# A change to a kernel

A Trainium2 kernel in raw Bass. Each change is traced through the code before it is run; then its result is given, and at the end why.

## The kernel

This version passes the check below. Parts that the changes do not touch are left out, as marked.

~~~python
import math
from contextlib import ExitStack
import concourse.bass as bass
from concourse import mybir
def gated_xattn_moe_kernel(
    nc: bass.Bass,
    x: bass.AP,
    ctx_t: bass.AP,
    g_xattn: bass.AP,
    g_ffn: bass.AP,
    wq: bass.AP,
    bq: bass.AP,
    wkv: bass.AP,
    bkv: bass.AP,
    wp: bass.AP,
    bp: bass.AP,
    wg_t: bass.AP,
    w_up: bass.AP,
    w_down: bass.AP,
    out: bass.AP,
):
    f32, bf16, i16 = mybir.dt.float32, mybir.dt.bfloat16, mybir.dt.int16
    ALU, ACT, AX = mybir.AluOpType, mybir.ActivationFunctionType, mybir.AxisListType
    P = 128
    NTOK, D = x.shape
    DC = D // P
    NKEY = ctx_t.shape[2]
    H, HD = 16, 32
    HG = P // HD
    NG = H // HG
    T = (NTOK + P - 1) // P
    TAIL = NTOK - (T - 1) * P
    KT = (NKEY + P - 1) // P
    KPAD = KT * P
    E = wg_t.shape[2]
    EX = w_up.shape[0]
    INTER = w_up.shape[2] // (2 * DC)
    IC = w_down.shape[2] // D
    IW = [min(P, INTER - P * c) for c in range(IC)]
    EG, TOPG, TOPK = 4, 2, 4
    LN_EPS = 1e-5
    QSCALE = 1.0 / math.sqrt(HD)
    LOG255 = math.log(255.0)
    BANK = 512
    BANK_SPANS = lambda banks: [(a * BANK, min(b * BANK, NKEY) - a * BANK) for a, b in zip(banks, banks[1:])]
    MAX_SPANS, MAX_BANK = BANK_SPANS([0, 2, 3, 5, 6]), [0, 2]
    EXP_SPANS, EXP_BANK = BANK_SPANS([0, 2, 4, 6]), [3, 5]
    NM, NE, OUT_BANK = len(MAX_SPANS), len(EXP_SPANS), 7
    ctx = ExitStack()
    with ctx:
        def sb(name, shape, dt):
            return ctx.enter_context(nc.sbuf_tensor(name, shape, dt))
        def sem(name):
            return ctx.enter_context(nc.semaphore(name))
        key_parts = nc.dram_tensor("key_parts", [KPAD, H * P], bf16, kind="Internal").ap()
        arena_a = sb("arena_a", [P, DC * KPAD], f32)
        arena_b = sb("arena_b", [P, 4608], f32)
        x_sb = sb("x_sb", [P, T, D], f32)
        w_qkv = sb("w_qkv", [P, 3, DC, D], f32)
        bias_rows = sb("bias_rows", [P, 3, D], f32)
        bv_col = sb("bv_col", [P, NG], f32)
        xt = sb("xt", [P, T * D], f32)
        q_t = sb("q_t", [P, H, T * P], bf16)
        v_q = sb("v_q", [P, KT, D], bf16)
# ... lines 65 to 67 left out
        proj_r = sb("proj_r", [P, 2, D], f32)
        parts = sb("parts", [P, 2, H, HG, HD], bf16)
        ident = sb("ident", [P, P], f32)
        gates = sb("gates", [P, 2], f32)
# ... lines 72 to 89 left out
        score = sb("score", [P, T, E], f32)
        tok = sb("tok", [P, T], f32)
        grp = sb("grp", [P, T, EG], f32)
        grp_rank = sb("grp_rank", [P, T, EG], f32)
        rank = sb("rank", [P, T, E], f32)
        weight = sb("weight", [P, T, EX], f32)
        before = sb("before", [P, E, E], f32)
        before_g = sb("before_g", [P, EG, EG], f32)
        ps = ctx.enter_context(nc.psum_tensor("ps", [P, 8, BANK], f32))
        ps_flat = ps[:, :, :].rearrange("p b n -> p (b n)")
        ctx_sb = arena_a[:, :].rearrange("p (k n) -> p k n", k=DC)
        def bf_view(a, cols):
            return arena_a[:, a:a + cols // 2].bitcast(bf16)
# ... lines 103 to 105 left out
        p_bf = [bf_view(half * (4 + i), KPAD) for i in range(2)]
        p_t = [bf_view(half * (6 + i), KPAD).rearrange("p (c q) -> p c q", q=P) for i in range(2)]
        UPC, DNC = 2 * DC * INTER, IC * D
        up_sb = [arena_a[:, i * (UPC + DNC):i * (UPC + DNC) + UPC].rearrange("p (w k n) -> p w k n", w=2, k=DC)
                 for i in range(2)]
        down_sb = [arena_a[:, i * (UPC + DNC) + UPC:(i + 1) * (UPC + DNC)].rearrange("p (c n) -> p c n", c=IC)
                   for i in range(2)]
        xn = arena_b[:, 0:T * D].rearrange("p (t d) -> p t d", t=T)
        v_f = arena_b[:, 0:KPAD]
        v_i = arena_b[:, KPAD:KPAD + half].bitcast(i16)
# ... lines 116 to 120 left out
        x2_t = q_f32[:, DC * T * P:2 * DC * T * P].rearrange("p (k q) -> p k q", k=DC)
        y_sb = v_q[:, :, :].rearrange("p c d -> p (c d)").bitcast(f32)[:, 0:T * D].rearrange("p (t d) -> p t d", t=T)
        wp_sb = w_qkv[:, 0, :, :]
        h_act = proj_f
        h_mul = proj_d
        h_t = proj_r
        rank_tmp = arena_b[:, 0:T * E * E].rearrange("p (t e f) -> p t e f", t=T, e=E)
        rank_eq = arena_b[:, T * E * E:2 * T * E * E].rearrange("p (t e f) -> p t e f", t=T, e=E)
        s_x, s_wq, s_wk, s_wv, s_wp, s_small = map(sem, ["x_in", "wq_in", "wk_in", "wv_in", "wp_in", "small_in"])
        s_ctx = sem("ctx_in")
        s_pad = sem("pads_zeroed")
# ... lines 132 to 135 left out
        s_tr = sem("transposes_done")
# ... lines 137 to 142 left out
        s_mid = sem("middle_part_ready")
        s_parts = sem("low_part_ready")
# ... lines 145 to 161 left out
        s_av = sem("head_output_done")
# ... lines 163 to 169 left out
        s_lg = sem("logits_done")
        s_lgc = sem("logits_centred")
        s_sc = sem("score_exps_done")
        s_w = sem("routing_weights_ready")
        s_up_in = [sem("up_weights_in_0"), sem("up_weights_in_1")]
        s_dn_in = [sem("down_weights_in_0"), sem("down_weights_in_1")]
        s_h = sem("up_products_done")
        s_silu = sem("silu_done")
        s_hm = sem("hidden_ready")
        s_htr = sem("hidden_transposes_done")
        s_ht = sem("hidden_transposed_copied")
        s_y = sem("down_product_done")
        s_ya = sem("expert_added")
        s_store = sem("output_ready")
        s_done = sem("output_stored")
        s_dve = sem("dve_chain")
        s_act = sem("act_chain")
        s_pool = sem("pool_chain")
        s_sp = sem("sp_waits_passed")
        NP = T + KT
        def spread(a, shape):
            return a.unsqueeze(2).to_broadcast(shape)
        NTILE = H * T
        UN = 2 * T
        BODIES = NTILE // UN
        EB = EX // 2
        block = ctx.enter_context(nc.Block())
        @block.sync
        def _(sp):
            sp.wait_ge(s_pad, 1)
            sp.dma_start(x_sb[:, 0:T - 1, :], x[0:(T - 1) * P, :].rearrange("(t p) d -> p t d", p=P)).then_inc(s_x, 16)
            sp.dma_start(x_sb[0:TAIL, T - 1, :], x[(T - 1) * P:NTOK, :]).then_inc(s_x, 16)
            sp.dma_start(w_qkv[:, 0, :, :], wq.rearrange("(k p) n -> p k n", p=P)).then_inc(s_wq, 16)
            sp.dma_start(bias_rows[:, 0, :], bq.unsqueeze(0).to_broadcast([P, D])).then_inc(s_small, 16)
            sp.dma_start(bias_rows[:, 1, :], bkv[0:D].unsqueeze(0).to_broadcast([P, D])).then_inc(s_small, 16)
            sp.dma_start(bias_rows[:, 2, :], bp.unsqueeze(0).to_broadcast([P, D])).then_inc(s_small, 16)
            sp.dma_start(gates[:, 0:1], g_xattn.unsqueeze(0).to_broadcast([P, 1])).then_inc(s_small, 16)
# ... lines 207 to 229 left out
            def wait_tile(sem_, value):
                sp.wait_ge(sem_, value)
                sp.sem_inc(s_sp, 1)
# ... lines 233 to 235 left out
            def transpose_p(n, k):
                wait_tile(s_conv, n - 1)
                if not isinstance(n, int) or n >= 4:
                    wait_tile(s_av, n - 3)
                sp.dma_start_transpose(p_t[k % 2], p_bf[k % 2]).then_inc(s_pt[k % 2], 16)
            def tiles(i, first, last):
                for k in range(UN):
                    n = i * UN + k
                    if not first or k >= 2:
                        transpose_p(n, k)
                    if k == 2:
                        if not first:
                            wait_tile(s_qb, NE * (i * UN))
                        load_keys(i * 2 + 1, 1)
                    if k == T + 2 and not last:
                        wait_tile(s_qb, NE * (i * UN + T))
                        load_keys(i * 2 + 2, 0)
# ... lines 253 to 258 left out
            tiles(BODIES - 1, False, True)
            for k in range(2):
                transpose_p(NTILE + k, k)
            def load_expert(e, slot):
                sp.dma_start(arena_a[:, slot * (UPC + DNC):slot * (UPC + DNC) + UPC].unsqueeze(1),
                             w_up[bass.ds(e, 1)].rearrange("e p n -> p e n")).then_inc(s_up_in[slot], 16)
                sp.dma_start(arena_a[:, slot * (UPC + DNC) + UPC:(slot + 1) * (UPC + DNC)].unsqueeze(1),
                             w_down[bass.ds(e, 1)].rearrange("e p n -> p e n")).then_inc(s_dn_in[slot], 16)
            sp.wait_ge(s_av, NTILE)
            load_expert(0, 0)
            load_expert(1, 1)
            with sp.Fori(1, EB) as b:
                for slot in range(2):
                    sp.wait_ge(s_y, (b * 2 + slot - 1) * T)
                    load_expert(b * 2 + slot, slot)
            for t in range(T):
                rows = P if t < T - 1 else TAIL
                sp.wait_ge(s_store, t + 1)
                sp.dma_start(out[t * P:t * P + rows, :], y_sb[0:rows, t, :]).then_inc(s_done, 16)
            sp.wait_ge(s_done, 16 * T)
        @block.tensor
        def _(pe):
            mm = nc.tensor.matmul
            def transpose_tokens(src, done, ready, wait_count, copied, base):
                for t in range(T):
                    pe.wait_ge(ready, wait_count(t))
# ... lines 285 to 307 left out
            NV = (NKEY + BANK - 1) // BANK
# ... lines 309 to 347 left out
            def before_tile(i, k, d):
                return (i, k - d) if k >= d else (i - 1, k - d + UN)
# ... lines 350 to 387 left out
            transpose_tokens(xn, s_tr, s_xn, lambda t: T + t + 1, s_xt, T)
            pe.wait_ge(s_xt, 2 * T)
            for t in range(T):
                for k in range(DC):
                    last = mm(ps[:, 4, t * E:(t + 1) * E], x2_t[:, k, t * P:(t + 1) * P], wg_sb[:, k, :],
                              start=(k == 0), stop=(k == DC - 1))
            last.then_inc(s_lg, 1)
            def up(b, slot, t, u):
                for w in range(2):
                    for k in range(DC):
                        last = mm(ps[:, 2 * (t % 2) + w, 0:INTER], x2_t[:, k, t * P:(t + 1) * P],
                                  up_sb[slot][:, w, k, :], start=(k == 0), stop=(k == DC - 1))
                last.then_inc(s_h, 1)
            def down(b, slot, t, u):
                pe.wait_ge(s_hm, u + 1)
                for c in range(IC):
                    last = nc.tensor.transpose(ps[0:IW[c], 4, c * P:(c + 1) * P],
                                               h_mul[:, u_par(t, slot), c * P:c * P + IW[c]], ident[:, :])
                last.then_inc(s_htr, 1)
                pe.wait_ge(s_ht, u + 1)
                for c in range(IC):
                    last = mm(ps[:, 6 + u_par(t, slot), :], h_t[0:IW[c], u_par(t, slot), c * P:(c + 1) * P],
                              down_sb[slot][0:IW[c], c, :], start=(c == 0), stop=(c == IC - 1))
                last.then_inc(s_y, 1)
            def u_par(t, slot):
                return (slot * T + t) % 2
            def experts(b, first):
                for slot in range(2):
                    pe.wait_ge(s_up_in[slot], 16 * (b + 1))
                    pe.wait_ge(s_dn_in[slot], 16 * (b + 1))
                    for t in range(T):
                        u = (b * 2 + slot) * T + t
                        if not (first and slot == 0 and t == 0):
                            pe.wait_ge(s_hm, u)
                        up(b, slot, t, u)
                        down(b, slot, t, u)
            pe.wait_ge(s_lgc, 1)
            experts(0, True)
            with pe.Fori(1, EB) as b:
                experts(b, False)
        @block.scalar
        def _(act):
            chain = [0]
            def link(ins):
                chain[0] += 1
                ins.then_inc(s_act, 1)
                act.wait_ge(s_act, chain[0])
            act.wait_ge(s_var, 1)
            nc.scalar.activation(std[:, :], std[:, :], ACT.Sqrt).then_inc(s_std, 1)
            def copy_transposed(done, count, copied, dst, scale=None):
                for t in range(T):
                    act.wait_ge(done, count + t + 1)
                    src = ps[:, t % 2, :].rearrange("p (k q) -> p k q", k=DC)
                    if scale is None:
                        last = nc.scalar.copy(dst[:, :, t * P:(t + 1) * P], src)
                    else:
                        for k in range(DC):
                            last = nc.scalar.activation(dst[:, k, t * P:(t + 1) * P], src[:, k, :], ACT.Copy,
                                                        scale=scale[:, k:k + 1])
                    last.then_inc(copied, 1)
# ... lines 448 to 461 left out
            NV = (NKEY + BANK - 1) // BANK
# ... lines 463 to 489 left out
            def tiles(i, first):
                for k in range(UN):
                    n = i * UN + k
                    exps(i, n, k)
                    if k >= 3:
                        keep_output(i, n - 3, k - 3)
                    elif not first:
                        keep_output(i - 1, n - 3, k - 3 + UN)
# ... lines 498 to 503 left out
            copy_transposed(s_otr, 0, s_ot, attn_t, v_step)
            act.wait_ge(s_var, 2)
            nc.scalar.activation(std[:, :], std[:, :], ACT.Sqrt).then_inc(s_std, 1)
            copy_transposed(s_tr, T, s_xt, x2_t)
            act.wait_ge(s_lgc, 1)
            nc.scalar.activation(score[:, :, :], logit[:, :, :], ACT.Exp).then_inc(s_sc, 1)
            def hidden(u, k):
                act.wait_ge(s_h, u + 1)
                nc.scalar.activation(h_act[:, k % 2, 0:INTER], ps[:, 2 * (k % T % 2), 0:INTER], ACT.Silu
                                     ).then_inc(s_silu, 1)
                act.wait_ge(s_htr, u + 1)
                for c in range(IC):
                    last = nc.scalar.copy(h_t[0:IW[c], k % 2, c * P:(c + 1) * P], ps[0:IW[c], 4, c * P:(c + 1) * P])
                last.then_inc(s_ht, 1)
            with act.Fori(0, EB) as b:
                for k in range(2 * T):
                    hidden(b * 2 * T + k, k)
        @block.vector
        def _(dve):
            v = nc.vector
            chain = [0]
            def link(ins):
                chain[0] += 1
                ins.then_inc(s_dve, 1)
                dve.wait_ge(s_dve, chain[0])
# ... lines 529 to 576 left out
            NV = (NKEY + BANK - 1) // BANK
# ... lines 578 to 611 left out
            def tiles(i, first, base):
                for k in range(UN):
                    n = i * UN + k
                    if k >= 2:
                        to_bf16(i, n, k - 2)
                    elif not first:
                        to_bf16(i - 1, n, k - 2 + UN)
                    maximum(i, n, k, base)
# ... lines 620 to 651 left out
            link(v.tensor_reduce(grp[:, :, :], score[:, :, :].rearrange("p t (g e) -> p t g e", g=EG), AX.X, ALU.max))
            def ranks(dst, a, n, mask, tmp, eq):
                shape = [P, T, n, n]
                other, own = a.unsqueeze(2).to_broadcast(shape), a.unsqueeze(3).to_broadcast(shape)
                v.tensor_tensor(tmp, other, own, ALU.is_gt)
                link(v.tensor_tensor(eq, other, own, ALU.is_equal))
                link(v.tensor_tensor(eq, eq, mask.unsqueeze(1).to_broadcast(shape), ALU.mult))
                link(v.tensor_tensor(tmp, tmp, eq, ALU.add))
                link(v.tensor_reduce(dst, tmp, AX.X, ALU.add))
            dve.wait_ge(s_tr, 2 * T)
            small = lambda a: arena_b[:, a:a + T * EG * EG].rearrange("p (t e f) -> p t e f", t=T, e=EG)
            dve.wait_ge(s_pool, 4)
            ranks(grp_rank[:, :, :], grp[:, :, :], EG, before_g[:, :, :], small(0), small(T * EG * EG))
            link(v.tensor_scalar(grp[:, :, :], grp_rank[:, :, :], TOPG - 0.5, None, ALU.is_lt))
            link(v.tensor_scalar(grp_rank[:, :, :], grp[:, :, :], -1.0, None, ALU.add))
            by_group = lambda a: a.rearrange("p t (g e) -> p t g e", g=EG)
# ... lines 668 to 670 left out
            link(v.tensor_tensor(by_group(logit[:, :, :]), by_group(logit[:, :, :]),
                                 grp_rank[:, :, :].unsqueeze(3).to_broadcast(gs), ALU.add))
            ranks(rank[:, :, :], logit[:, :, :], E, before[:, :, :], rank_tmp, rank_eq)
            link(v.tensor_scalar(rank[:, :, :], rank[:, :, :], TOPK - 0.5, None, ALU.is_lt))
            v.memset(weight[:, :, E:EX], 1.0)
            link(v.tensor_tensor(weight[:, :, 0:E], rank[:, :, :], score[:, :, :], ALU.mult))
            v.memset(y_sb[:, :, :], 0.0).then_inc(s_ya, 1)
            def expert_tile(b, k):
                slot, t = divmod(k, T)
                u = b * 2 * T + k
                dve.wait_ge(s_silu, u + 1)
                v.tensor_tensor(h_mul[:, k % 2, 0:INTER], ps[:, 2 * (t % 2) + 1, 0:INTER], h_act[:, k % 2, 0:INTER],
                                ALU.mult).then_inc(s_hm, 1)
                dve.wait_ge(s_y, u + 1)
                dve.wait_ge(s_ya, u + 1)
                v.scalar_tensor_tensor(y_sb[:, t, :], ps[:, 6 + k % 2, :], weight[:, t, bass.ds(b * 2 + slot, 1)],
                                       y_sb[:, t, :], ALU.mult, ALU.add).then_inc(s_ya, 1)
            with dve.Fori(0, EB) as b:
                for k in range(2 * T):
                    expert_tile(b, k)
            dve.wait_ge(s_ya, EX * T + 1)
            for t in range(T):
                v.scalar_tensor_tensor(y_sb[:, t, :], y_sb[:, t, :], gates[:, 1:2], x_sb[:, t, :],
                                       ALU.mult, ALU.add).then_inc(s_store, 1)
        @block.gpsimd
        def _(pool):
            p = nc.gpsimd
            p.memset(x_sb[:, T - 1, :], 0.0).then_inc(s_pad, 1)
            p.memset(ctx_sb[:, :, NKEY:KPAD], 0.0).then_inc(s_pool, 1)
            p.memset(ident[:, :], 0.0).then_inc(s_pool, 1)
            pool.wait_ge(s_pool, 2)
            p.affine_select(out=ident[:, :], in_=ident[:, :], compare_op=ALU.not_equal, fill=1.0, base=0,
                            pattern=[[-1, P]], channel_multiplier=1).then_inc(s_ident, 1)
            p.memset(before[:, :, :], 1.0).then_inc(s_pool, 1)
            pool.wait_ge(s_pool, 3)
            p.affine_select(out=before[:, :, :], in_=before[:, :, :], compare_op=ALU.is_gt, fill=0.0, base=0,
                            pattern=[[1, E], [-1, E]], channel_multiplier=0).then_inc(s_pool, 1)
            p.memset(before_g[:, :, :], 1.0).then_inc(s_ident, 1)
            pool.wait_ge(s_ident, 2)
            p.affine_select(out=before_g[:, :, :], in_=before_g[:, :, :], compare_op=ALU.is_gt, fill=0.0, base=0,
                            pattern=[[1, EG], [-1, EG]], channel_multiplier=0).then_inc(s_pool, 1)
            for kt in range(KT):
                j = T + kt
                b = j % 2
                heads = lambda a: a.rearrange("p (h d) -> p h d", h=H)
                pool.wait_ge(s_kd, kt + 1)
                pool.wait_ge(s_hi, kt + 1)
                p.tensor_tensor(heads(proj_r[:, b, :]), heads(proj_d[:, b, :]), parts[:, b, :, 0, :],
                                ALU.subtract).then_inc(s_rest, 1)
                pool.wait_ge(s_rest, kt + 1)
                pool.wait_ge(s_mid, kt + 1)
                p.tensor_tensor(parts[:, b, :, 2, :], heads(proj_r[:, b, :]), parts[:, b, :, 1, :],
                                ALU.subtract).then_inc(s_parts, 1)
def kernel(**inputs):
    import numpy as _np
    import concourse.bacc as _bacc
    from concourse import mybir as _mybir
    from concourse.bass_utils import run_bass_kernel_spmd as _run
    P = 128
    a = {k: _np.asarray(v) for k, v in inputs.items()}
    x, ctx = a["x"], a["ctx_2048"]
    D = x.shape[-1]
    DC = D // P
    w1, w3, w2 = a["L0_ffn_W1"], a["L0_ffn_W3"], a["L0_ffn_W2"]
    E, I = w1.shape[:2]
    s1 = a["L0_ffn_Ws1"].reshape(-1, I, D)
    s3 = a["L0_ffn_Ws3"].reshape(-1, I, D)
    s2 = a["L0_ffn_Ws2"].reshape(D, -1, I).transpose(1, 0, 2)
    IC = (I + P - 1) // P
    def up(w):
        return w.reshape(-1, I, DC, P).transpose(0, 3, 2, 1)
    def down(w):
        full = _np.zeros((w.shape[0], IC * P, D), w.dtype)
        full[:, :I] = w.transpose(0, 2, 1)
        return full.reshape(-1, IC, P, D).transpose(0, 2, 1, 3)
    ups = _np.stack([_np.concatenate([up(w1), up(s1)]), _np.concatenate([up(w3), up(s3)])], axis=2)
    downs = _np.concatenate([down(w2), down(s2)])
    laid = {
        "x": x.reshape(-1, D),
        "ctx_t": ctx.reshape(-1, DC, P).transpose(2, 1, 0),
        "g_xattn": a["g_xattn"],
        "g_ffn": a["g_ffn"],
        "wq": a["L0_xattn_Wq"],
        "bq": a["L0_xattn_bq"],
        "wkv": a["L0_xattn_Wkv"],
        "bkv": a["L0_xattn_bkv"],
        "wp": a["L0_xattn_Wp"],
        "bp": a["L0_xattn_bp"],
        "wg_t": a["L0_ffn_Wg"].reshape(E, DC, P).transpose(2, 1, 0),
        "w_up": ups.reshape(ups.shape[0], P, -1),
        "w_down": downs.reshape(downs.shape[0], P, -1),
    }
    laid = {k: _np.ascontiguousarray(v) for k, v in laid.items()}
    nc = _bacc.Bacc("TRN2", target_bir_lowering=False, num_devices=1)
    args = [nc.dram_tensor(f"in_{k}", v.shape, _mybir.dt.from_np(v.dtype), kind="ExternalInput").ap()
            for k, v in laid.items()]
    args.append(nc.dram_tensor("out_0", laid["x"].shape, _mybir.dt.float32, kind="ExternalOutput").ap())
    gated_xattn_moe_kernel(nc, *args)
    r = _run(nc, [{f"in_{k}": v for k, v in laid.items()}], core_ids=[0])
    return r.results[0]["out_0"].reshape(x.shape)
~~~

## The check

Each version is built for the chip and then run in the instruction-level simulator with its race detector on. The run must end, and the outputs must be finite and agree with the reference within bounds. A version can fail by a data race, a semaphore race, a deadlock, NaN or inf, wrong values, a read of memory that it has not written, or a refusal by the build. The simulator fills memory that was never written with NaN and refuses most reads of bytes that still belong to an earlier tile.

## Change 1, to the kernel above

~~~diff
--- before.py
+++ after.py
@@ -38,6 +38,9 @@
     IC = w_down.shape[2] // D
     IW = [min(P, INTER - P * c) for c in range(IC)]
     EG, TOPG, TOPK = 4, 2, 4
+    SHARED = EX - E
+    MAXT = (NTOK * TOPK - E) // P + E + 1
+    MINT = NTOK * TOPK // P
     LN_EPS = 1e-5
     QSCALE = 1.0 / math.sqrt(HD)
     LOG255 = math.log(255.0)
@@ -53,6 +56,8 @@
         def sem(name):
             return ctx.enter_context(nc.semaphore(name))
         key_parts = nc.dram_tensor("key_parts", [KPAD, H * P], bf16, kind="Internal").ap()
+        expert_in = nc.dram_tensor("expert_in", [(MAXT + 1) * P, D], f32, kind="Internal").ap()
+        expert_out = nc.dram_tensor("expert_out", [(MAXT + 1) * P, D], f32, kind="Internal").ap()
         arena_a = sb("arena_a", [P, DC * KPAD], f32)
         arena_b = sb("arena_b", [P, 4608], f32)
         x_sb = sb("x_sb", [P, T, D], f32)
@@ -92,7 +97,29 @@
         grp = sb("grp", [P, T, EG], f32)
         grp_rank = sb("grp_rank", [P, T, EG], f32)
         rank = sb("rank", [P, T, E], f32)
-        weight = sb("weight", [P, T, EX], f32)
+        sel = sb("sel", [P, T, E], f32)
+        sel_before = sb("sel_before", [P, T, E], f32)
+        sel_total = sb("sel_total", [P, E], f32)
+        slot_of = sb("slot_of", [P, T, E], f32)
+        slot_j = sb("slot_j", [P, TOPK, T], f32)
+        slot_i = sb("slot_i", [P, TOPK, T], mybir.dt.int32)
+        weight_j = sb("weight_j", [P, TOPK, T], f32)
+        valid = sb("valid", [P, 1], f32)
+        count = sb("count", [P, E], f32)
+        thresholds = sb("thresholds", [P, T - 1], f32)
+        tiles_of = sb("tiles_of", [P, E], f32)
+        first_tile = sb("first_tile", [P, E], f32)
+        end_tile = sb("end_tile", [P, E], f32)
+        tile_no = sb("tile_no", [P, MAXT], f32)
+        tile_expert = sb("tile_expert", [P, MAXT], f32)
+        tile_tmp = sb("tile_tmp", [P, MAXT], f32)
+        n_pairs = sb("n_pairs", [P, 2], mybir.dt.int32)
+        weight_col = sb("weight_col", [P, MAXT], mybir.dt.int32)
+        weight_need = sb("weight_need", [P, MAXT], mybir.dt.int32)
+        end_step = sb("end_step", [P, E], mybir.dt.int32)
+        iota_i = sb("iota_i", [P, MAXT], mybir.dt.int32)
+        upper = sb("upper", [P, P], f32)
+        ones = sb("ones", [P, P], f32)
         before = sb("before", [P, E, E], f32)
         before_g = sb("before_g", [P, EG, EG], f32)
         ps = ctx.enter_context(nc.psum_tensor("ps", [P, 8, BANK], f32))
@@ -106,10 +133,10 @@
         p_bf = [bf_view(half * (4 + i), KPAD) for i in range(2)]
         p_t = [bf_view(half * (6 + i), KPAD).rearrange("p (c q) -> p c q", q=P) for i in range(2)]
         UPC, DNC = 2 * DC * INTER, IC * D
-        up_sb = [arena_a[:, i * (UPC + DNC):i * (UPC + DNC) + UPC].rearrange("p (w k n) -> p w k n", w=2, k=DC)
-                 for i in range(2)]
-        down_sb = [arena_a[:, i * (UPC + DNC) + UPC:(i + 1) * (UPC + DNC)].rearrange("p (c n) -> p c n", c=IC)
-                   for i in range(2)]
+        SLOT = UPC + DNC
+        x_rows = xt[:, 0:2 * D].rearrange("p (b d) -> p b d", b=2)
+        xe_t = xt[:, 2 * D:4 * D].rearrange("p (b k q) -> p b k q", b=2, k=DC)
+        y_rows = xt[:, 4 * D:6 * D].rearrange("p (b d) -> p b d", b=2)
         xn = arena_b[:, 0:T * D].rearrange("p (t d) -> p t d", t=T)
         v_f = arena_b[:, 0:KPAD]
         v_i = arena_b[:, KPAD:KPAD + half].bitcast(i16)
@@ -124,8 +151,16 @@
         h_act = proj_f
         h_mul = proj_d
         h_t = proj_r
-        rank_tmp = arena_b[:, 0:T * E * E].rearrange("p (t e f) -> p t e f", t=T, e=E)
-        rank_eq = arena_b[:, T * E * E:2 * T * E * E].rearrange("p (t e f) -> p t e f", t=T, e=E)
+        v_q32 = v_q[:, :, :].rearrange("p c d -> p (c d)").bitcast(f32)
+        rank_tmp = arena_a[:, 2 * SLOT:2 * SLOT + T * E * E].rearrange("p (t e f) -> p t e f", t=T, e=E)
+        rank_eq = v_q32[:, T * D:T * D + T * E * E].rearrange("p (t e f) -> p t e f", t=T, e=E)
+        part_words = parts[:, :, :, :, :].rearrange("p b h g d -> p (b h g d)").bitcast(f32)
+        past = part_words[:, 0:MAXT * E].rearrange("p (s e) -> p s e", e=E)
+        prefix = part_words[:, MAXT * E:(MAXT + E) * E].rearrange("p (e f) -> p e f", f=E)
+        over = part_words[:, (MAXT + E) * E:(MAXT + E + T - 1) * E].rearrange("p (e t) -> p e t", e=E)
+        pick = part_words[:, (MAXT + E + T - 1) * E:(MAXT + E + 2 * T - 1) * E].rearrange("p (t e) -> p t e", e=E)
+        NGATHER = 8
+        gathered = arena_b[:, 0:NGATHER * D].rearrange("p (b d) -> p b d", b=NGATHER)
         s_x, s_wq, s_wk, s_wv, s_wp, s_small = map(sem, ["x_in", "wq_in", "wk_in", "wv_in", "wp_in", "small_in"])
         s_ctx = sem("ctx_in")
         s_pad = sem("pads_zeroed")
@@ -170,29 +205,43 @@
         s_lg = sem("logits_done")
         s_lgc = sem("logits_centred")
         s_sc = sem("score_exps_done")
-        s_w = sem("routing_weights_ready")
-        s_up_in = [sem("up_weights_in_0"), sem("up_weights_in_1")]
-        s_dn_in = [sem("down_weights_in_0"), sem("down_weights_in_1")]
+        s_sel = sem("selection_ready")
+        s_pos = sem("positions_done")
+        s_slots = sem("slots_ready")
+        s_zero = sem("zeros_ready")
+        s_xz = sem("expert_in_zeroed")
+        s_scat = [sem(f"tokens_scattered_{j}") for j in range(TOPK)]
+        s_win = [sem("weights_in_0"), sem("weights_in_1")]
+        s_wready = sem("expert_weights_ready")
+        s_xr = [sem("expert_rows_in_0"), sem("expert_rows_in_1")]
+        s_xtr = sem("expert_rows_transposes_done")
+        s_xec = sem("expert_rows_transposed_copied")
         s_h = sem("up_products_done")
         s_silu = sem("silu_done")
         s_hm = sem("hidden_ready")
         s_htr = sem("hidden_transposes_done")
         s_ht = sem("hidden_transposed_copied")
         s_y = sem("down_product_done")
-        s_ya = sem("expert_added")
+        s_ya = sem("down_product_read")
+        s_ys = [sem("expert_rows_out_0"), sem("expert_rows_out_1")]
+        s_all_out = sem("all_expert_rows_out")
+        s_gat = [sem(f"outputs_gathered_{b}") for b in range(NGATHER)]
+        s_comb = sem("output_combined")
         s_store = sem("output_ready")
         s_done = sem("output_stored")
         s_dve = sem("dve_chain")
         s_act = sem("act_chain")
         s_pool = sem("pool_chain")
         s_sp = sem("sp_waits_passed")
+        def rows_in(s, q):
+            return 16 * (s // 2 + 1) if isinstance(s, int) else (s - q) * 8 + 16
         NP = T + KT
         def spread(a, shape):
             return a.unsqueeze(2).to_broadcast(shape)
         NTILE = H * T
         UN = 2 * T
         BODIES = NTILE // UN
-        EB = EX // 2
+        SU = SHARED * T
         block = ctx.enter_context(nc.Block())
         @block.sync
         def _(sp):
@@ -259,18 +308,29 @@
             tiles(BODIES - 1, False, True)
             for k in range(2):
                 transpose_p(NTILE + k, k)
-            def load_expert(e, slot):
-                sp.dma_start(arena_a[:, slot * (UPC + DNC):slot * (UPC + DNC) + UPC].unsqueeze(1),
-                             w_up[bass.ds(e, 1)].rearrange("e p n -> p e n")).then_inc(s_up_in[slot], 16)
-                sp.dma_start(arena_a[:, slot * (UPC + DNC) + UPC:(slot + 1) * (UPC + DNC)].unsqueeze(1),
-                             w_down[bass.ds(e, 1)].rearrange("e p n -> p e n")).then_inc(s_dn_in[slot], 16)
+            def load_weights(n):
+                slot = n % 2
+                sp.dma_start(arena_a[:, slot * SLOT:slot * SLOT + UPC], w_up[n]).then_inc(s_win[slot], 16)
+                sp.dma_start(arena_a[:, slot * SLOT + UPC:(slot + 1) * SLOT], w_down[n]).then_inc(s_win[slot], 16)
             sp.wait_ge(s_av, NTILE)
-            load_expert(0, 0)
-            load_expert(1, 1)
-            with sp.Fori(1, EB) as b:
-                for slot in range(2):
-                    sp.wait_ge(s_y, (b * 2 + slot - 1) * T)
-                    load_expert(b * 2 + slot, slot)
+            def weights_ready(n):
+                sp.wait_ge(s_win[n % 2], 32 * (n // 2 + 1))
+                sp.sem_inc(s_wready, 1)
+            load_weights(0)
+            load_weights(1)
+            weights_ready(0)
+            for n in range(2, EX):
+                weights_ready(n - 1)
+                if n - 2 < SHARED:
+                    sp.wait_ge(s_y, T * (n - 1))
+                else:
+                    if n - 2 == SHARED:
+                        sp.wait_ge(s_slots, 1)
+                    e = n - 2 - SHARED
+                    sp.wait_ge(s_y, sp.value_load(end_step[0:1, e:e + 1], min_val=1, max_val=SU + MAXT))
+                    sp.sem_inc(s_sp, 1)
+                load_weights(n)
+            weights_ready(EX - 1)
             for t in range(T):
                 rows = P if t < T - 1 else TAIL
                 sp.wait_ge(s_store, t + 1)
@@ -392,39 +452,85 @@
                     last = mm(ps[:, 4, t * E:(t + 1) * E], x2_t[:, k, t * P:(t + 1) * P], wg_sb[:, k, :],
                               start=(k == 0), stop=(k == DC - 1))
             last.then_inc(s_lg, 1)
-            def up(b, slot, t, u):
-                for w in range(2):
-                    for k in range(DC):
-                        last = mm(ps[:, 2 * (t % 2) + w, 0:INTER], x2_t[:, k, t * P:(t + 1) * P],
-                                  up_sb[slot][:, w, k, :], start=(k == 0), stop=(k == DC - 1))
-                last.then_inc(s_h, 1)
-            def down(b, slot, t, u):
+            pe.wait_ge(s_sel, 1)
+            flat = lambda a: a.rearrange("p t e -> p (t e)")
+            mm(ps[:, 5, 0:T * E], upper[:, :], flat(sel[:, :, :]), start=True, stop=False)
+            mm(ps[:, 5, 0:T * E], ones[:, :], flat(sel_before[:, :, :]), start=False, stop=True)
+            mm(ps[:, 6, 0:E], ones[:, :], sel_total[:, :], start=True, stop=True).then_inc(s_pos, 1)
+            def up(src, col, q, w):
+                for k in range(DC):
+                    last = mm(ps[:, 1 + 2 * q + w, 0:INTER], src(k),
+                              arena_a[:, bass.ds(col + (w * DC + k) * INTER, INTER)],
+                              start=(k == 0), stop=(k == DC - 1))
+                return last
+            def transpose_hidden(u, q):
                 pe.wait_ge(s_hm, u + 1)
+                if not isinstance(u, int) or u >= 1:
+                    pe.wait_ge(s_ht, u)
                 for c in range(IC):
-                    last = nc.tensor.transpose(ps[0:IW[c], 4, c * P:(c + 1) * P],
-                                               h_mul[:, u_par(t, slot), c * P:c * P + IW[c]], ident[:, :])
+                    last = nc.tensor.transpose(ps[0:IW[c], 5, c * P:(c + 1) * P],
+                                               h_mul[:, q, c * P:c * P + IW[c]], ident[:, :])
                 last.then_inc(s_htr, 1)
+            def down(u, col, q):
                 pe.wait_ge(s_ht, u + 1)
+                if not isinstance(u, int) or u >= 2:
+                    pe.wait_ge(s_ya, u - 1)
                 for c in range(IC):
-                    last = mm(ps[:, 6 + u_par(t, slot), :], h_t[0:IW[c], u_par(t, slot), c * P:(c + 1) * P],
-                              down_sb[slot][0:IW[c], c, :], start=(c == 0), stop=(c == IC - 1))
+                    last = mm(ps[:, 6 + q, :], h_t[0:IW[c], q, c * P:(c + 1) * P],
+                              arena_a[0:IW[c], bass.ds(col + UPC + c * D, D)], start=(c == 0), stop=(c == IC - 1))
                 last.then_inc(s_y, 1)
-            def u_par(t, slot):
-                return (slot * T + t) % 2
-            def experts(b, first):
-                for slot in range(2):
-                    pe.wait_ge(s_up_in[slot], 16 * (b + 1))
-                    pe.wait_ge(s_dn_in[slot], 16 * (b + 1))
-                    for t in range(T):
-                        u = (b * 2 + slot) * T + t
-                        if not (first and slot == 0 and t == 0):
-                            pe.wait_ge(s_hm, u)
-                        up(b, slot, t, u)
-                        down(b, slot, t, u)
-            pe.wait_ge(s_lgc, 1)
-            experts(0, True)
-            with pe.Fori(1, EB) as b:
-                experts(b, False)
+            def transpose_rows(s, q):
+                pe.wait_ge(s_xr[q], rows_in(s, q))
+                if not isinstance(s, int) or s >= 1:
+                    pe.wait_ge(s_xec, s)
+                for k in range(DC):
+                    last = nc.tensor.transpose(ps[:, 0, k * P:(k + 1) * P], x_rows[:, q, k * P:(k + 1) * P],
+                                               ident[:, :])
+                last.then_inc(s_xtr, 1)
+            for u in range(SU):
+                part, t = divmod(u, T)
+                q = u % 2
+                if t == 0:
+                    pe.wait_ge(s_wready, part + 1)
+                src = lambda k: x2_t[:, k, t * P:(t + 1) * P]
+                if u >= 2:
+                    pe.wait_ge(s_hm, u - 1)
+                up(src, (part % 2) * SLOT, q, 0)
+                if u:
+                    transpose_hidden(u - 1, 1 - q)
+                up(src, (part % 2) * SLOT, q, 1).then_inc(s_h, 1)
+                if u:
+                    down(u - 1, ((u - 1) // T % 2) * SLOT, 1 - q)
+            transpose_rows(0, 0)
+            def routed(s, q, col, col_before):
+                u = SU + s
+                src = lambda k: xe_t[:, q, k, :]
+                pe.wait_ge(s_xec, s + 1)
+                pe.wait_ge(s_hm, u - 1)
+                up(src, col, q, 0)
+                transpose_hidden(u - 1, 1 - q)
+                up(src, col, q, 1).then_inc(s_h, 1)
+                transpose_rows(s + 1, 1 - q)
+                down(u - 1, col_before, 1 - q)
+            def column(s):
+                return pe.value_load(weight_col[0:1, bass.ds(s, 1)], min_val=0, max_val=SLOT)
+            def pair(b, first):
+                s0, s1 = b * 2, b * 2 + 1
+                before = ((SU - 1) // T % 2) * SLOT if first else column(s0 - 1)
+                c0, c1 = column(s0), column(s1)
+                need = [pe.value_load(weight_need[0:1, bass.ds(s, 1)], min_val=1, max_val=EX) for s in (s0, s1)]
+                pe.wait_ge(s_wready, need[0])
+                routed(s0, 0, c0, before)
+                pe.wait_ge(s_wready, need[1])
+                routed(s1, 1, c1, c0)
+            pe.wait_ge(s_slots, 1)
+            pairs = pe.value_load(n_pairs[0:1, 0:1], min_val=E // 2, max_val=MAXT // 2)
+            pair(0, True)
+            with pe.Fori(1, pairs) as b:
+                pair(b, False)
+            last_column = column(pairs * 2 - 1)
+            transpose_hidden(SU + pairs * 2 - 1, 1)
+            down(SU + pairs * 2 - 1, last_column, 1)
         @block.scalar
         def _(act):
             chain = [0]
@@ -507,17 +613,33 @@
             copy_transposed(s_tr, T, s_xt, x2_t)
             act.wait_ge(s_lgc, 1)
             nc.scalar.activation(score[:, :, :], logit[:, :, :], ACT.Exp).then_inc(s_sc, 1)
-            def hidden(u, k):
+            def silu(u, q):
                 act.wait_ge(s_h, u + 1)
-                nc.scalar.activation(h_act[:, k % 2, 0:INTER], ps[:, 2 * (k % T % 2), 0:INTER], ACT.Silu
-                                     ).then_inc(s_silu, 1)
+                nc.scalar.activation(h_act[:, q, 0:INTER], ps[:, 1 + 2 * q, 0:INTER], ACT.Silu).then_inc(s_silu, 1)
+            def copy_hidden(u, q):
                 act.wait_ge(s_htr, u + 1)
                 for c in range(IC):
-                    last = nc.scalar.copy(h_t[0:IW[c], k % 2, c * P:(c + 1) * P], ps[0:IW[c], 4, c * P:(c + 1) * P])
+                    last = nc.scalar.copy(h_t[0:IW[c], q, c * P:(c + 1) * P], ps[0:IW[c], 5, c * P:(c + 1) * P])
                 last.then_inc(s_ht, 1)
-            with act.Fori(0, EB) as b:
-                for k in range(2 * T):
-                    hidden(b * 2 * T + k, k)
+            def copy_rows(s, q):
+                act.wait_ge(s_xtr, s + 1)
+                nc.scalar.copy(xe_t[:, q, :, :], ps[:, 0, :].rearrange("p (k q) -> p k q", k=DC)).then_inc(s_xec, 1)
+            act.wait_ge(s_xz, 32)
+            for u in range(SU):
+                if u:
+                    copy_hidden(u - 1, (u - 1) % 2)
+                silu(u, u % 2)
+            copy_rows(0, 0)
+            def routed(s, q):
+                copy_hidden(SU + s - 1, 1 - q)
+                silu(SU + s, q)
+                copy_rows(s + 1, 1 - q)
+            act.wait_ge(s_slots, 1)
+            pairs = act.value_load(n_pairs[0:1, 0:1], min_val=E // 2, max_val=MAXT // 2)
+            with act.Fori(0, pairs) as b:
+                for q in range(2):
+                    routed(b * 2 + q, q)
+            copy_hidden(SU + pairs * 2 - 1, 1)
         @block.vector
         def _(dve):
             v = nc.vector
@@ -658,10 +780,11 @@
                 link(v.tensor_tensor(eq, eq, mask.unsqueeze(1).to_broadcast(shape), ALU.mult))
                 link(v.tensor_tensor(tmp, tmp, eq, ALU.add))
                 link(v.tensor_reduce(dst, tmp, AX.X, ALU.add))
-            dve.wait_ge(s_tr, 2 * T)
-            small = lambda a: arena_b[:, a:a + T * EG * EG].rearrange("p (t e f) -> p t e f", t=T, e=EG)
-            dve.wait_ge(s_pool, 4)
-            ranks(grp_rank[:, :, :], grp[:, :, :], EG, before_g[:, :, :], small(0), small(T * EG * EG))
+            small = lambda a: a.rearrange("p t e f -> p (t e f)")[:, 0:T * EG * EG].rearrange(
+                "p (t e f) -> p t e f", t=T, e=EG)
+            dve.wait_ge(s_pool, 8)
+            dve.wait_ge(s_av, NTILE)
+            ranks(grp_rank[:, :, :], grp[:, :, :], EG, before_g[:, :, :], small(rank_tmp), small(rank_eq))
             link(v.tensor_scalar(grp[:, :, :], grp_rank[:, :, :], TOPG - 0.5, None, ALU.is_lt))
             link(v.tensor_scalar(grp_rank[:, :, :], grp[:, :, :], -1.0, None, ALU.add))
             by_group = lambda a: a.rearrange("p t (g e) -> p t g e", g=EG)
@@ -671,27 +794,97 @@
             link(v.tensor_tensor(by_group(logit[:, :, :]), by_group(logit[:, :, :]),
                                  grp_rank[:, :, :].unsqueeze(3).to_broadcast(gs), ALU.add))
             ranks(rank[:, :, :], logit[:, :, :], E, before[:, :, :], rank_tmp, rank_eq)
-            link(v.tensor_scalar(rank[:, :, :], rank[:, :, :], TOPK - 0.5, None, ALU.is_lt))
-            v.memset(weight[:, :, E:EX], 1.0)
-            link(v.tensor_tensor(weight[:, :, 0:E], rank[:, :, :], score[:, :, :], ALU.mult))
-            v.memset(y_sb[:, :, :], 0.0).then_inc(s_ya, 1)
-            def expert_tile(b, k):
-                slot, t = divmod(k, T)
-                u = b * 2 * T + k
+            link(v.tensor_scalar(sel[:, :, :], rank[:, :, :], TOPK - 0.5, None, ALU.is_lt))
+            link(v.tensor_scalar(sel[:, T - 1, :], sel[:, T - 1, :], valid[:, 0:1], None, ALU.mult))
+            link(v.memset(sel_before[:, 0, :], 0.0))
+            for t in range(1, T):
+                link(v.tensor_tensor(sel_before[:, t, :], sel_before[:, t - 1, :], sel[:, t - 1, :], ALU.add))
+            v.tensor_tensor(sel_total[:, :], sel_before[:, T - 1, :], sel[:, T - 1, :], ALU.add).then_inc(s_sel, 1)
+            for j in range(TOPK):
+                link(v.scalar_tensor_tensor(pick[:, :, :], rank[:, :, :], float(j), score[:, :, :],
+                                            ALU.is_equal, ALU.mult))
+                link(v.tensor_reduce(weight_j[:, j, :], pick[:, :, :], AX.X, ALU.add))
+            dve.wait_ge(s_pos, 1)
+            link(v.tensor_copy(count[:, :], ps[:, 6, 0:E]))
+            shape = [P, E, T - 1]
+            link(v.tensor_tensor(over[:, :, :], count[:, :].unsqueeze(2).to_broadcast(shape),
+                                 thresholds[:, :].unsqueeze(1).to_broadcast(shape), ALU.is_gt))
+            link(v.tensor_reduce(tiles_of[:, :], over[:, :, :], AX.X, ALU.add))
+            link(v.tensor_scalar(tiles_of[:, :], tiles_of[:, :], 1.0, None, ALU.add))
+            link(v.tensor_tensor(prefix[:, :, :], before[:, :, :],
+                                 tiles_of[:, :].unsqueeze(1).to_broadcast([P, E, E]), ALU.mult))
+            link(v.tensor_reduce(first_tile[:, :], prefix[:, :, :], AX.X, ALU.add))
+            link(v.tensor_tensor(end_tile[:, :], first_tile[:, :], tiles_of[:, :], ALU.add))
+            link(v.tensor_scalar(end_step[:, :], end_tile[:, :], float(SU), None, ALU.add))
+            for less in range(2):
+                link(v.tensor_scalar(n_pairs[:, less:less + 1], end_tile[:, E - 1:E], 0.5, 0.25 - less, ALU.mult, ALU.add))
+            link(v.tensor_scalar(first_tile[:, :], first_tile[:, :], float(P), None, ALU.mult))
+            link(v.tensor_tensor(slot_of[:, :, :], ps[:, 5, 0:T * E].rearrange("p (t e) -> p t e", t=T),
+                                 first_tile[:, :].unsqueeze(1).to_broadcast([P, T, E]), ALU.add))
+            for j in range(TOPK):
+                link(v.scalar_tensor_tensor(pick[:, :, :], rank[:, :, :], float(j), slot_of[:, :, :],
+                                            ALU.is_equal, ALU.mult))
+                link(v.tensor_reduce(slot_j[:, j, :], pick[:, :, :], AX.X, ALU.add))
+            link(v.tensor_copy(slot_i[:, :, :], slot_j[:, :, :]))
+            shape = [P, MAXT, E]
+            link(v.tensor_tensor(past[:, :, :], end_tile[:, :].unsqueeze(1).to_broadcast(shape),
+                                 tile_no[:, :].unsqueeze(2).to_broadcast(shape), ALU.is_le))
+            link(v.tensor_reduce(tile_expert[:, :], past[:, :, :], AX.X, ALU.add))
+            link(v.tensor_scalar(tile_expert[:, :], tile_expert[:, :], float(E - 1), None, ALU.min))
+            link(v.tensor_scalar(weight_need[:, :], tile_expert[:, :], float(SHARED + 1), None, ALU.add))
+            link(v.tensor_scalar(weight_col[:, :], tile_expert[:, :], 0.5, -0.25, ALU.mult, ALU.add))
+            link(v.tensor_scalar(tile_tmp[:, :], weight_col[:, :], -2.0, None, ALU.mult))
+            link(v.tensor_tensor(tile_tmp[:, :], tile_tmp[:, :], tile_expert[:, :], ALU.add))
+            v.tensor_scalar(weight_col[:, :], tile_tmp[:, :], float(SLOT), None, ALU.mult).then_inc(s_slots, 1)
+            def gate(u, q):
                 dve.wait_ge(s_silu, u + 1)
-                v.tensor_tensor(h_mul[:, k % 2, 0:INTER], ps[:, 2 * (t % 2) + 1, 0:INTER], h_act[:, k % 2, 0:INTER],
+                if not isinstance(u, int) or u >= 2:
+                    dve.wait_ge(s_htr, u - 1)
+                v.tensor_tensor(h_mul[:, q, 0:INTER], ps[:, 2 + 2 * q, 0:INTER], h_act[:, q, 0:INTER],
                                 ALU.mult).then_inc(s_hm, 1)
+            def keep_shared(u):
+                part, t = divmod(u, T)
                 dve.wait_ge(s_y, u + 1)
-                dve.wait_ge(s_ya, u + 1)
-                v.scalar_tensor_tensor(y_sb[:, t, :], ps[:, 6 + k % 2, :], weight[:, t, bass.ds(b * 2 + slot, 1)],
-                                       y_sb[:, t, :], ALU.mult, ALU.add).then_inc(s_ya, 1)
-            with dve.Fori(0, EB) as b:
-                for k in range(2 * T):
-                    expert_tile(b, k)
-            dve.wait_ge(s_ya, EX * T + 1)
-            for t in range(T):
-                v.scalar_tensor_tensor(y_sb[:, t, :], y_sb[:, t, :], gates[:, 1:2], x_sb[:, t, :],
-                                       ALU.mult, ALU.add).then_inc(s_store, 1)
+                if part == 0:
+                    v.tensor_copy(y_sb[:, t, :], ps[:, 6 + u % 2, :]).then_inc(s_ya, 1)
+                else:
+                    dve.wait_ge(s_ya, u)
+                    v.tensor_tensor(y_sb[:, t, :], ps[:, 6 + u % 2, :], y_sb[:, t, :], ALU.add).then_inc(s_ya, 1)
+            def keep_routed(s, q, stored):
+                dve.wait_ge(s_y, SU + s + 1)
+                if stored is not None:
+                    dve.wait_ge(s_ys[q], stored)
+                v.tensor_copy(y_rows[:, q, :], ps[:, 6 + (SU + q) % 2, :]).then_inc(s_ya, 1)
+            for u in range(SU):
+                gate(u, u % 2)
+                if u:
+                    keep_shared(u - 1)
+            gate(SU, 0)
+            keep_shared(SU - 1)
+            gate(SU + 1, 1)
+            keep_routed(0, 0, None)
+            pairs = dve.value_load(n_pairs[0:1, 0:1], min_val=E // 2, max_val=MAXT // 2)
+            before_last = dve.value_load(n_pairs[0:1, 1:2], min_val=E // 2 - 1, max_val=MAXT // 2 - 1)
+            with dve.Fori(1, pairs) as b:
+                gate(SU + b * 2, 0)
+                keep_routed(b * 2 - 1, 1, b * 16 - 16)
+                gate(SU + b * 2 + 1, 1)
+                keep_routed(b * 2, 0, b * 16)
+            keep_routed(pairs * 2 - 1, 1, before_last * 16)
+            for n in range(T * TOPK):
+                t, j = divmod(n, TOPK)
+                rows = P if t < T - 1 else TAIL
+                dve.wait_ge(s_gat[n % NGATHER], 16 * (n // NGATHER + 1))
+                if n == 0:
+                    dve.wait_ge(s_ya, SU)
+                if j:
+                    dve.wait_ge(s_comb, n)
+                v.scalar_tensor_tensor(y_sb[0:rows, t, :], gathered[0:rows, n % NGATHER, :], weight_j[0:rows, j, t:t + 1],
+                                       y_sb[0:rows, t, :], ALU.mult, ALU.add).then_inc(s_comb, 1)
+                if j == TOPK - 1:
+                    dve.wait_ge(s_comb, n + 1)
+                    v.scalar_tensor_tensor(y_sb[0:rows, t, :], y_sb[0:rows, t, :], gates[0:rows, 1:2],
+                                           x_sb[0:rows, t, :], ALU.mult, ALU.add).then_inc(s_store, 1)
         @block.gpsimd
         def _(pool):
             p = nc.gpsimd
@@ -709,6 +902,17 @@
             pool.wait_ge(s_ident, 2)
             p.affine_select(out=before_g[:, :, :], in_=before_g[:, :, :], compare_op=ALU.is_gt, fill=0.0, base=0,
                             pattern=[[1, EG], [-1, EG]], channel_multiplier=0).then_inc(s_pool, 1)
+            p.memset(ones[:, :], 1.0).then_inc(s_pool, 1)
+            pool.wait_ge(s_pool, 6)
+            p.affine_select(out=upper[:, :], in_=ones[:, :], compare_op=ALU.is_gt, fill=0.0, base=0,
+                            pattern=[[1, P]], channel_multiplier=-1).then_inc(s_pool, 1)
+            p.affine_select(out=valid[:, :], in_=ones[:, 0:1], compare_op=ALU.is_gt, fill=0.0, base=TAIL,
+                            pattern=[[0, 1]], channel_multiplier=-1).then_inc(s_zero, 1)
+            p.iota(iota_i[:, :], [[1, MAXT]], base=0, channel_multiplier=0).then_inc(s_zero, 1)
+            pool.wait_ge(s_zero, 2)
+            p.tensor_copy(tile_no[:, :], iota_i[:, :]).then_inc(s_zero, 1)
+            pool.wait_ge(s_zero, 3)
+            p.tensor_scalar(thresholds[:, :], tile_no[:, 1:T], float(P), None, ALU.mult).then_inc(s_pool, 1)
             for kt in range(KT):
                 j = T + kt
                 b = j % 2
@@ -721,6 +925,48 @@
                 pool.wait_ge(s_mid, kt + 1)
                 p.tensor_tensor(parts[:, b, :, 2, :], heads(proj_r[:, b, :]), parts[:, b, :, 1, :],
                                 ALU.subtract).then_inc(s_parts, 1)
+            pool.wait_ge(s_mid, KT)
+            pool.wait_ge(s_parts, KT)
+            p.memset(proj_r[:, 0, :], 0.0).then_inc(s_zero, 1)
+            pool.wait_ge(s_zero, 4)
+            pool.dma_start(expert_in.rearrange("(n p) d -> p n d", p=P),
+                           proj_r[:, 0, :].unsqueeze(1).to_broadcast([P, MAXT + 1, D])).then_inc(s_xz, 16)
+            pool.dma_start(expert_out[MINT * P:, :].rearrange("(n p) d -> p n d", p=P),
+                           proj_r[:, 0, :].unsqueeze(1).to_broadcast([P, MAXT + 1 - MINT, D])).then_inc(s_xz, 16)
+            pool.wait_ge(s_slots, 1)
+            pool.wait_ge(s_xz, 32)
+            for n in range(T * TOPK):
+                t, j = divmod(n, TOPK)
+                rows = P if t < T - 1 else TAIL
+                p.indirect_dma_start(out=expert_in, out_offset=bass.IndirectOffsetOnAxis(ap=slot_i[0:rows, j, t:t + 1], axis=0),
+                                     in_=xn[0:rows, t, :], in_offset=None).then_inc(s_scat[j], 16)
+            for j in range(TOPK):
+                pool.wait_ge(s_scat[j], 16 * T)
+            def load_rows(s, q):
+                pool.dma_start(x_rows[:, q, :], expert_in[bass.ds(s * P, P), :]).then_inc(s_xr[q], 16)
+            def store_rows(s, q):
+                pool.wait_ge(s_ya, SU + s + 1)
+                pool.dma_start(expert_out[bass.ds(s * P, P), :], y_rows[:, q, :]).then_inc(s_ys[q], 16)
+            load_rows(0, 0)
+            load_rows(1, 1)
+            pairs = pool.value_load(n_pairs[0:1, 0:1], min_val=E // 2, max_val=MAXT // 2)
+            with pool.Fori(0, pairs) as b:
+                for q in range(2):
+                    s = b * 2 + q
+                    pool.wait_ge(s_xtr, s + 1)
+                    load_rows(s + 2, q)
+                    store_rows(s, q)
+            for q in range(2):
+                pool.wait_ge(s_ys[q], pairs * 16)
+                pool.sem_inc(s_all_out, 1)
+            for n in range(T * TOPK):
+                t, j = divmod(n, TOPK)
+                rows = P if t < T - 1 else TAIL
+                if n >= NGATHER:
+                    pool.wait_ge(s_comb, n - NGATHER + 1)
+                p.indirect_dma_start(out=gathered[0:rows, n % NGATHER, :], out_offset=None, in_=expert_out,
+                                     in_offset=bass.IndirectOffsetOnAxis(ap=slot_i[0:rows, j, t:t + 1], axis=0)
+                                     ).then_inc(s_gat[n % NGATHER], 16)
 def kernel(**inputs):
     import numpy as _np
     import concourse.bacc as _bacc
@@ -743,8 +989,8 @@
         full = _np.zeros((w.shape[0], IC * P, D), w.dtype)
         full[:, :I] = w.transpose(0, 2, 1)
         return full.reshape(-1, IC, P, D).transpose(0, 2, 1, 3)
-    ups = _np.stack([_np.concatenate([up(w1), up(s1)]), _np.concatenate([up(w3), up(s3)])], axis=2)
-    downs = _np.concatenate([down(w2), down(s2)])
+    ups = _np.stack([_np.concatenate([up(s1), up(w1)]), _np.concatenate([up(s3), up(w3)])], axis=2)
+    downs = _np.concatenate([down(s2), down(w2)])
     laid = {
         "x": x.reshape(-1, D),
         "ctx_t": ctx.reshape(-1, DC, P).transpose(2, 1, 0),
~~~

### Trace

1. Hunks in order.
- Constants: SHARED, MAXT, MINT.
- DRAM: `expert_in` and `expert_out`, each (MAXT+1)*P rows.
- SBUF: about twenty small tensors, with `weight` removed.
- Views: `x_rows`, `xe_t`, `y_rows` in `xt`; `rank_tmp` in `arena_a` past 2*SLOT; `rank_eq` in `v_q`; `past`, `prefix`, `over`, `pick` in `parts`; `gathered` in `arena_b`.
- Semaphores: s_sel, s_pos, s_slots, s_zero, s_xz, s_scat, s_win, s_wready, s_xr, s_xtr, s_xec, s_ys, s_all_out, s_gat, s_comb.
- SP: weight loads gated by s_y.
- PE: count matmuls in banks 5 and 6; shared and routed pipelines in banks 0 to 7.
- ACT: silu, copies.
- DVE: routing, gate, keep, combine.
- Pool: constants, zeroing, scatter, row loads and stores, gather.
- Host: shared experts first.

2. Shapes. The output of `down` is D=512 wide, DC=4. `y_rows` ends at 6*D of `xt`'s T*D, so T>=6. Taking E=16, T=8, NTOK=900 as an example, MAXT=3584//128+17=45. `part_words` has 2048 words; the views need (45+16+15)*16=1216. `gathered` takes 4096 of 4608. `rank_eq` ends at 8*768=6144, which equals KT*256 for KT=24. The growth is about 4 KiB, but the SBUF total cannot be formed because allocations are left out; this stays a residual risk.

3. Pool constants. s_pool reaches 5 with `before_g`, 6 with `ones`, 7 with `upper`, 8 with `thresholds`. DVE waits 8, which is all of them. `valid`, `iota_i` and `tile_no` are covered by `pool.wait_ge(s_zero, 3)` ahead of `thresholds`. The wait for s_zero 2 separates `iota` from the copy. `upper[p,j]` keeps 1 for j>p, so the matmul gives an exclusive prefix over partitions. PE reads `upper` and `ones` after s_sel, which follows DVE's wait.

4. Does `rank_tmp` overwrite live attention data? `dve.wait_ge(s_av, NTILE)` orders it after the last use of `p_t`, whose transposes had read `p_bf`. `rank_eq` and `part_words` are under the same wait: all value products and key-part reads are past. The old `s_tr` wait protected `xn`, which this version no longer overwrites there. That removal is sound.

5. Routing arithmetic. `tiles_of` is 1 plus the number of thresholds 128..(T-1)*128 below the count: count 0 gives 1, 128 gives 1, 129 gives 2. `first_tile` sums f<e. n_pairs is end*0.5+0.25: 30 gives 15.25, converted to 15; 31 gives 15.75, converted to 16 under rounding to nearest. weight_col: e=0 gives -0.25 to 0, e=1 gives 0.25 to 0, e=2 gives 0.75 to 1; then e-2*that is the parity. Truncation would break this; the Trainium skill does not say which conversion applies, but the constants are centred for rounding. Invalid tail tokens are masked by `valid`, and slots are unique, as the skill's DMA page demands for scatter. Each DVE dependence goes through `link`.

6. Banks 5 and 6: can `transpose_hidden(0)` hit bank 5 while DVE reads positions? It waits s_hm 1, and `gate(0)` comes after the linked `slot_of` read. Bank 6 is first rewritten by `down(0)`, later still. Bank 4 held logits, and `up` at q=1 follows `pe.wait_ge(s_sel, 1)`, itself past the logits read. Closed.

7. Shared pipeline, u=2: `up` into banks 1 and 2 waits s_hm 1, so silu(0) and gate(0) have read. `gate(2)` waits s_htr 1 before `h_mul[0]`. `copy_hidden(2)` waits s_htr 3, and that transpose was issued after `down(0)`; matmuls complete in program order by the skill. `down(2)` waits s_ya 1. `h_t` aliases `proj_r`, the zero source: `act.wait_ge(s_xz, 32)` closes that, as both zeroing DMAs total exactly 32.

8. Weights. Slot parity is (SHARED+e)%2; the earlier EX//2 loop implies EX even, so with E=16 SHARED is even. Load n=2 waits s_y T; n=3 waits 2T=SU if SHARED=2. Could that hang? `down(SU-1)` sits inside routed(0), which needs s_wready 3, raised by `weights_ready(2)` before the wait of load 3's own slot? The loop at n=3 runs `weights_ready(2)` first, then waits s_y. It proceeds. For expert e, the last `down` sits in the next expert's first tile, whose readiness comes before SP waits on end_step[e]. No cycle. Each slot's 32 is fully awaited before the next load shares its semaphore.

9. Routed rows. Trip 0: load_rows(0), load_rows(1); transpose(0) waits 16, transpose(1) 16 on slot 1, transpose(2) 32 on slot 0. At b=5: transpose(11) waits 10*8+16=96, six loads of slot 1. Pool waits s_xtr s+1 before reusing `x_rows[q]`, loads s+2 first, then stores s. PE needs load s+2 before `down(s)`, so the load-then-store order avoids a cycle. `xe_t[q]` is rewritten after the transpose issued behind `up(s-1)`.

10. Row outputs. keep_routed(2b-1) waits s_ys[1] 16(b-1): b=1 gives 0, with no earlier store in slot 1. keep_routed(2b) waits 16b, all b earlier stores. The last waits (pairs-1)*16. `y_rows` is safe.

11. Is the last load outside `expert_in`? It is tile 2*pairs+1. Real tiles are at most MAXT-1. With MAXT=45, pairs is at most 22 and the tile is 45, the last of 46. An even MAXT would overrun by one tile at the extreme; typical counts stay below, but a static range check could object. NTOK is not printed. The rows read were zeroed, so no NaN arises.

12. End of loops. DVE's last gate is SU+2*pairs-1, ACT's last silu the same, then copy_hidden; PE finishes with transpose_hidden and down of that index. s_ya reaches SU+2*pairs and the final stores complete. Pool waits both s_ys at pairs*16 before gathering, so DRAM rows are landed. Unstored rows from MINT*P are zeroed.

13. Gather. It overwrites `xn` in `arena_b` after all s_scat reach 16T. Slot n%8 waits s_comb n-7. DVE waits 16*(n//8+1) per slot semaphore, one DMA in flight on each. Accumulation waits s_comb n; the first waits s_ya SU. `weight_j` was linked. Host order matches shared first.

14. Weighing. No printed line gives a race or a cycle. The riskiest new access is the zero source sharing bytes with `h_t`, closed by `act.wait_ge(s_xz, 32)`. Residual risks are SBUF space, the range of the last row load, and the integer conversion. The forecast is a pass.

Verdict before the run: it passes the check (chance of passing: 74 in 100).

### Result

The version passed the check.

## Why change 1 passed

A near version failed with a data race:

~~~text
RaceCondition: Single-core race (core 0)
WRITE(proj_r) without proper synchronization with prior op READ(proj_r) that updates expert_in_zeroed to 16, but this WRITE only waited on expert_in_zeroed >= 0. The prior op is SDMA packets on SWDGE queue 0 (qPoolDynamic) engines 0,1,2,3,4,5,6,7,8,9,10,11,12,13,14,15 (#0 on engine 0).
Prior Instruction I-11470 :  PL DMACopy wait:S[zeros_ready]>=4 out=[dt.float32@expert_in_set:[[512, 128], [65536, 42], [1, 512]]] in=[dt.float32@proj_r_set:[[1024, 128], [0, 42], [1, 512]]] queue=qPoolDynamic mode=Copy oob_is_err=True cce_op=AluOpType.bypass single_packet=False ant_dge_precooked=False  update:S[expert_in_zeroed]+=16
[cut]
~~~

From that version to this one (the hunks that bear on the fault; 10 others are left out):

~~~diff
--- before.py
+++ after.py
@@ -620,4 +625,5 @@
                 act.wait_ge(s_xtr, s + 1)
                 nc.scalar.copy(xe_t[:, q, :, :], ps[:, 0, :].rearrange("p (k q) -> p k q", k=DC)).then_inc(s_xec, 1)
+            act.wait_ge(s_xz, 32)
             for u in range(SU):
                 if u:
@@ -924,6 +932,8 @@
             pool.dma_start(expert_in.rearrange("(n p) d -> p n d", p=P),
                            proj_r[:, 0, :].unsqueeze(1).to_broadcast([P, MAXT + 1, D])).then_inc(s_xz, 16)
+            pool.dma_start(expert_out[MINT * P:, :].rearrange("(n p) d -> p n d", p=P),
+                           proj_r[:, 0, :].unsqueeze(1).to_broadcast([P, MAXT + 1 - MINT, D])).then_inc(s_xz, 16)
             pool.wait_ge(s_slots, 1)
-            pool.wait_ge(s_xz, 16)
+            pool.wait_ge(s_xz, 32)
             for n in range(T * TOPK):
                 t, j = divmod(n, TOPK)
~~~

The easiest place to break is the zero source. Pool clears `proj_r[:, 0, :]` and DMAs broadcast it into DRAM, while `h_t = proj_r` lets the ScalarE write the same bytes in `copy_hidden`. Here two such DMAs each raise `s_xz` by 16. `act.wait_ge(s_xz, 32)` stands before ACT's first `copy_hidden`, so both reads are complete. The DMA page of the Trainium skill gives the rule: only the full increment shows that a DMA has finished, and with two DMAs on one semaphore an intermediate value does not show that the first is done. So 32 is the right value.

The near version lacked that wait. Its message names I-11470, the broadcast into `expert_in`, as the prior READ(proj_r), and says the WRITE "only waited on expert_in_zeroed >= 0". The writer is not named; it is likely `copy_hidden(0, 0)`, which writes `h_t` slot 0. Pool's own wait on `s_xz` orders the scatters, not ACT. The added ACT wait supplies the missing edge, and it also covers the added broadcast into `expert_out`.

The message decides that the pair was unordered; the code shows the alias and the wait that orders it. Whether the near version would go wrong on a chip is not run.

The trace in hindsight. The forecast was right. Step 7 decided it: it found that `h_t` aliases `proj_r` and closed the hazard with the ACT wait at 32, and step 14 ranked it as the riskiest access. Step 2's NTOK=900 and E=16 were an assumed example. The near message prints 42 tiles, so MAXT is 41: `pairs` is at most 20 and the last row load is tile 41, the last of 42, which closes step 11's doubt. The pass settles SBUF space for the build and, in the simulator only, the rounding left open in step 5. The attention reads behind step 4 rest partly on left-out lines.

To carry over. When a dead buffer becomes a DMA source and is also an alias for a later engine output, check that the engine writing the alias waits for the full completion count of every DMA reading it, or for a signal that another engine sends after its own wait for that count; a wait on the issuing engine alone does not order the other engine.
